# A change to a kernel

A Trainium2 kernel in raw Bass. Each change is traced through the code before it is run; then its result is given, and at the end why.

## The inputs

From the reference program:

~~~python
kernel_name = 'mk_seq_preln_d1_jaxref_r2_9c740d'
~~~

The reference program's inputs, by name, type and shape:

~~~text
L0_attn_x: float32 [8, 1024, 512]
L0_attn_W_DQ: float32 [512, 128]
L0_attn_W_UQ: float32 [128, 512]
L0_attn_W_QR: float32 [128, 256]
L0_attn_W_DKV: float32 [512, 128]
L0_attn_W_UK: float32 [128, 512]
L0_attn_W_UV: float32 [128, 512]
L0_attn_W_KR: float32 [512, 16]
L0_attn_W_O: float32 [512, 512]
L0_ffn_w_gate: float32 [1408, 512]
L0_ffn_w_up: float32 [1408, 512]
L0_ffn_w_down: float32 [512, 1408]
~~~

## The kernel

This version passes the check below. Parts that the changes do not touch are left out, as marked.

~~~python
from contextlib import ExitStack
import numpy as np
import concourse.bass as bass
from concourse import mybir
F32 = mybir.dt.float32
F32R = mybir.dt.float32r
I32 = mybir.dt.int32
U8 = mybir.dt.uint8
ALU = mybir.AluOpType
ACT = mybir.ActivationFunctionType
AX_X = mybir.AxisListType.X
P = 128
# ... lines 13 to 18 left out
NI = 4
GROUPS = HEADS // NI
# ... lines 21 to 36 left out
def own(eng, sem, count):
    eng.wait_ge(sem, count)
# ... lines 39 to 48 left out
def fp4_scales(dve, x, amax, scale, inv, sem, base):
    dve.tensor_reduce(amax, blocks_of(x), AX_X, ALU.max, apply_absolute_value=True).then_inc(sem, 1)
    own(dve, sem, base + 1)
    dve.tensor_scalar(scale, amax, SIXTH * MAGIC, MIN_SCALE * MAGIC, ALU.mult, ALU.max).then_inc(sem, 1)
    own(dve, sem, base + 2)
    dve.reciprocal(inv, scale).then_inc(sem, 1)
    own(dve, sem, base + 3)
# ... lines 56 to 60 left out
def fp4_half_scales(dve, x, amax, scale, inv, sem, base):
    dve.tensor_reduce(amax, blocks_of(x), AX_X, ALU.max, apply_absolute_value=True).then_inc(sem, 1)
    own(dve, sem, base + 1)
    dve.tensor_scalar(scale, amax, SIXTH / 2, MIN_SCALE / 2, ALU.mult, ALU.max).then_inc(sem, 1)
    own(dve, sem, base + 2)
    dve.reciprocal(inv, scale).then_inc(sem, 1)
    own(dve, sem, base + 3)
    dve.tensor_scalar(inv, inv, TIES / CODE_STEP, None, ALU.mult).then_inc(sem, 1)
def fp4_round(dve, y, big, tmp, sem, base):
    bits = big.bitcast(I32)
    dve.tensor_scalar(bits, bits, EXPONENT, TOP_MANTISSA, ALU.bitwise_and, ALU.bitwise_or).then_inc(sem, 1)
    own(dve, sem, base + 1)
    dve.scalar_tensor_tensor(out=tmp, in0=big, scalar=1.5, in1=y, op0=ALU.max, op1=ALU.add).then_inc(sem, 1)
    own(dve, sem, base + 2)
# ... lines 75 to 83 left out
class Front:
    def __init__(self, nc, ctx, t):
        def sb(name, shape, dt=F32):
            return ctx.enter_context(nc.sbuf_tensor("sb_" + name, shape, dt, side="right"))
        def sem(name):
            return ctx.enter_context(nc.semaphore(name))
# ... lines 90 to 121 left out
    def load_raw(self, sp, g):
        for k in range(2):
            sp.dma_start(self.kq_raw[:, k], self.t["kq"][k, bass.ds(g * NI, NI)].rearrange("i p t -> (i p) t")
                         ).then_inc(self.raw_loaded, 16)
    def load_queries(self, sp, g, done, qr):
        sp.dma_start(qr[:].bitcast(F32), self.t["rq"][bass.ds(g * NI, NI)].rearrange("i s f t -> (i s f) t")
# ... lines 128 to 133 left out
def projections(nc, t, B, front):
    with ExitStack() as ctx:
        def sb(name, shape, dt=F32):
            return ctx.enter_context(nc.sbuf_tensor("sb_" + name, shape, dt))
        def sem(name):
            return ctx.enter_context(nc.semaphore(name))
# ... lines 140 to 200 left out
        kq_v = t["kq"].rearrange("k (b m i) p t -> k b (i p) m t", m=GROUPS, i=NI)
# ... lines 202 to 215 left out
        def blocks(eng, body, peeled=1):
# ... lines 217 to 264 left out
            def body(n, b, half, last):
                def load_ahead(u):
                    if not (is_last(b) or half == 1 and isinstance(b, int) and b == B - 2):
                        sp.wait_ge(xin_free, (n + 2) * 2 + u + 1)
                        load_rows(b + 1 + half, 1 - half, u)
                cols = slice(half * BANK, (half + 1) * BANK)
                sp.wait_ge(rope_lo, n * 2 + 2 + 1)
                for s in range(2):
                    for copy in range(2):
                        sp.dma_start(t["kr"][s, b * 2 + copy, :, cols],
                                     kr_out[0:DR, half, s, :]).then_inc(stored[half], 16)
                for k, name in enumerate(("K1", "Q1")):
                    freed(sp, n, name)
                    sp.dma_start(kq_v[k, b, :, :, cols], kq_out[:, half, k]).then_inc(stored[half], 16)
                if not last:
                    sp.wait_ge(piece_ready, n + 1)
                    sp.dma_start(piece_in[:], t["w_all"][n + 1]).then_inc(piece_loaded, 16)
                if last:
                    return
                load_ahead(0)
                freed(sp, n, "V1")
                front.store_values(sp, b, half)
                load_ahead(1)
                sp.wait_ge(piece_done, n + 1)
                front.store_piece(sp, n)
                sp.wait_ge(rope_lo, n * 2 + 2 + 2)
                front.store_rope(sp, b, half)
                load_first_group(b, half)
            blocks(sp, body, 2)
        @block.gpsimd
        def _(pool):
# ... lines 296 to 298 left out
            def inverse_deviation(m):
# ... lines 300 to 303 left out
                own(pool, s_rstd, m * 2 + 2)
# ... lines 305 to 312 left out
            def body(n, b, half, last):
                for k, name in enumerate(("KR", "R")):
                    if name == "KR":
                        a, b_ = turned_kr[:, 0, :], turned_kr[:, 1, :]
                        hi, lo = kr_out[0:DR, half, 0, :], kr_out[0:DR, half, 1, :]
                    else:
                        a, b_ = turned[:, 0], turned[:, 1]
                        hi, lo = r_out[:, half, 0], r_out[:, half, 1]
                    (freed_last if last else freed)(pool, n, name)
                    pool.tensor_tensor(a, a, b_, ALU.add).then_inc(rope_sum, 1)
                    pool.wait_ge(rope_hi, n * 2 + k + 1)
                    pool.tensor_tensor(lo, a, hi, ALU.subtract).then_inc(rope_lo, 1)
                    if name == "KR" and not is_last(b):
                        inverse_deviation(n + 2)
# ... lines 327 to 354 left out
            def body(n, b, half, last):
                units = units_of(last)
                act.wait_ge(stored[half], b * STORES1 + STORES1)
                for name in units:
                    number = unit(n, units.index(name))
                    ps = ring[slot(units, name)]
                    if name[0] == "C":
                        act.wait_ge(ps_ready, number + 1)
                        act.copy(c_hi[:, int(name[1])], ps[:, 0]).then_inc(act_hi, 1)
                    elif name[0] == "X":
                        round_x(int(name[1]), number, slot(units, name))
                    elif name[0] in "KQ" and name != "KR":
                        k, m = "KQ".index(name[0]), int(name[1])
                        act.wait_ge(ps_ready, number + 1)
                        act.copy(kq_out[:, half, k, 2 * m:2 * m + 2, :], ps[:]).then_inc(act_free, 1)
                    elif name[0] == "V":
                        m = int(name[1])
                        act.wait_ge(ps_ready, number + 1)
                        act.copy(v_out[:, half, 2 * m:2 * m + 2, :], ps[:]).then_inc(act_free, 1)
                        if m == 1 and not is_last(b):
                            normalise(n + 2, 1)
                    if name == "Q1" and not is_last(b):
                        normalise(n + 2, 0)
                    if name == ("R" if last else "K1"):
                        act.wait_ge(rope_sum, n * 2 + 1)
                        act.copy(kr_out[0:DR, half, 0, :].bitcast(F32R), turned_kr[:, 0, :]).then_inc(rope_hi, 1)
                    if name == ("K1" if last else "V1"):
                        act.wait_ge(rope_sum, n * 2 + 2)
                        act.copy(r_out[:, half, 0].bitcast(F32R), turned[:, 0]).then_inc(rope_hi, 1)
            blocks(act, body)
        @block.vector
        def _(dve):
# ... lines 387 to 390 left out
            def row_stats(m):
# ... lines 392 to 395 left out
                own(dve, s_stat, m * 10 + 4)
# ... lines 397 to 399 left out
                own(dve, s_stat, m * 10 + 8)
# ... lines 401 to 403 left out
                dve.tensor_scalar(vareps[:], moments[:, :, 1], LN_EPS, None, ALU.add).then_inc(s_stat, 1)
            def rest_of_x(u, where, hi_count, free_count):
# ... lines 406 to 412 left out
                if u == 1:
                    own(dve, dve_free, free_count)
# ... lines 415 to 433 left out
            own(dve, s_wlo, 2)
            row_stats(1)
            y = blocks_of(piece_y[:])
            def quantise_first(n):
# ... lines 438 to 440 left out
                own(dve, piece_scaled, n * SCALES_STEPS + SCALES_STEPS)
# ... lines 442 to 444 left out
            def quantise_rest(n):
                own(dve, piece_ready, n + 1)
                dve.tensor_scalar(piece_big[:], piece_y[:], MAGIC, None, ALU.mult).then_inc(piece_magic, 1)
                own(dve, piece_magic, n + 1)
                fp4_round(dve, piece_y[:], piece_big[:], piece_tmp[:], piece_rounded, n * ROUND_STEPS)
                own(dve, piece_rounded, n * ROUND_STEPS + ROUND_STEPS)
                dve.tensor_tensor(y, y, spread(piece_scale[:], WP // QB), ALU.mult).then_inc(piece_done, 1)
            def body(n, b, half, last):
                units = units_of(last)
                his = [u for u in HI1 if u in units]
                for name in units:
                    number = unit(n, units.index(name))
                    ps = ring[slot(units, name)]
                    if name in HI1:
                        hi_count = n * len(HI1) + (2 + his.index(name) + 1)
                    if name[0] == "C":
                        k = int(name[1])
                        dve.wait_ge(act_hi, hi_count)
                        dve.tensor_tensor(c_lo[:, k], ps[:, 0], c_hi[:, k].bitcast(F32),
                                          ALU.subtract).then_inc(dve_free, 1)
                    elif name == "KR":
                        pos = slice(half * BANK, (half + 1) * BANK)
                        dve.wait_ge(ps_ready, number + 1)
                        dve.wait_ge(rope_lo, n * 2 + 1)
                        dve.tensor_tensor(turned_kr[:, 0, :], ps[0:DR, 0, :], rope[0:DR, 1, pos], ALU.mult)
                        dve.tensor_tensor(turned_kr[:, 1, :], ps[32:32 + DR, 0, :], rope[32:32 + DR, 3, pos],
                                          ALU.mult).then_inc(dve_free, 1)
                    elif name == "R":
                        pos = slice(half * BANK, (half + 1) * BANK)
                        dve.wait_ge(ps_ready, number + 1)
                        dve.wait_ge(rope_lo, n * 2 + 2)
                        dve.tensor_tensor(turned[:, 0], ps[:, 0, :].unsqueeze(1).to_broadcast([P, 2, BANK]),
                                          rope[:, 1:3, pos], ALU.mult)
                        dve.tensor_tensor(turned[:, 1], ps[:, 1, :].unsqueeze(1).to_broadcast([P, 2, BANK]),
                                          rope[:, 0:2, pos], ALU.mult).then_inc(dve_free, 1)
                        if not last:
                            quantise_rest(n)
                    elif name[0] == "X":
                        rest_of_x(int(name[1]), slot(units, name), hi_count,
                                  (n + 1) * len(FREED_BY_DVE) + (FREED_BY_DVE.index("X1") + 1))
                    if name == ("R" if last else "X1"):
                        if not is_last(b):
                            row_stats(n + 2)
                        quantise_first(n)
                        if last:
                            quantise_rest(n)
# ... lines 491 to 493 left out
        def _(pe):
# ... lines 495 to 510 left out
            def body(n, b, half, last):
                units = units_of(last)
                for place, name in enumerate(units):
                    number = unit(n, place)
                    ps = ring[slot(units, name)]
                    if place >= RING1:
                        before = units[place - RING1]
                        (freed_last if last and before in FREED_BY_DVE else freed)(pe, n, before)
                    else:
                        freed(pe, n - 1, UNITS1[place - RING1])
                    if name[0] == "X":
                        transposes(n + 1, int(name[1]), number, slot(units, name))
                        continue
                    xt = [(xt_hi[:, c, :], xt_lo[:, c, :]) for c in range(DC)]
                    ckv, cq = ((c_hi[:, k, :], c_lo[:, k, :]) for k in range(2))
                    if name[0] == "C":
                        if name == "C0":
                            pe.wait_ge(xt_done, n + 1)
                        k = 1 - int(name[1])
                        i = three(ps[:, 0, :], [(w(O_LAT + (2 * c + k) * P), xt[c]) for c in range(DC)])
                    elif name == "KR":
                        pe.wait_ge(s_wlo, 2)
                        i = three(ps[:, 0, :], [(w(O_KR + c * P), xt[c]) for c in range(DC)])
                    elif name[0] in "KQ":
                        if name in ("K0", "Q0") and not (last and name == "Q0"):
                            (freed_last if last else freed)(pe, n, "C0" if name == "K0" else "C1")
                        off, c = (O_UK, ckv) if name[0] == "K" else (O_UQ, cq)
                        for s in range(2):
                            i = three(ps[:, s, :], [(w(off + (2 * int(name[1]) + s) * P), c)])
                    elif name == "R":
                        if last:
                            freed_last(pe, n, "C1")
                        for k in range(2):
                            i = three(ps[:, k, :], [(w(O_QR + k * P), cq)])
                    else:
                        for s in range(2):
                            tok = slice((2 * int(name[1]) + s) * P, (2 * int(name[1]) + s + 1) * P)
                            i = three(ps[:, s, :], [((ckv[0][:, tok], ckv[1][:, tok]),
                                                     (w_hi[:, O_UV:O_QR], w_lo[:, O_UV:O_QR]))])
                    i.then_inc(ps_ready, 1)
            pe.wait_ge(s_wlo, 1)
            blocks(pe, body)
RING2 = 3
PROBS = 6
HALF = S // BANK
STEPS = [(half, j, max(0, P * (j - 4 * half))) for half in range(HALF) for j in range(4 * half + 4)]
NS = len(STEPS)
LOADS2 = 4 * 16
SUMS = [(4, 5), (6, 7)]
# ... lines 560 to 568 stand in the diff
FIRST_LATE = 28
LATE = {28: 7, 29: 8, 30: 9, 31: 10, 32: 2, 33: 1}
def slot_of(n):
    return LATE[n] if n >= FIRST_LATE else n % PREP_SLOTS
def used_in(n):
    return sum(slot_of(m) == slot_of(n) for m in range(n))
CHUNK = 2 * NI * S // P
class Ahead:
    def __init__(self, nc, ctx, t):
        def sb(name, shape, dt=F32):
            return ctx.enter_context(nc.sbuf_tensor("sb_" + name, shape, dt))
        def sem(name):
            return ctx.enter_context(nc.semaphore(name))
        self.ident = sb("ident3", [P, P])
        self.x1 = sb("x1", [P, 4, D])
        self.at_in = sb("at_in", [P, 2, GROUPS, P])
        self.inv_in = sb("inv_in", [P, GROUPS, P])
        self.chunk = sb("chunk", [P, CHUNK])
        self.stage = sb("stage", [P, PREP_SLOTS, D])
        self.wo_hi, self.wo_lo = (sb(f"wo_{x}", [P, GROUPS, D], F32R) for x in ("hi", "lo"))
        self.at_hi, self.at_lo = (sb(f"at_{x}", [P, GROUPS, P], F32R) for x in ("hi", "lo"))
        self.in_loaded = [sem(f"in_loaded{i}") for i in range(2)]
        self.x_loaded = [sem(f"ffn_x_loaded{i}") for i in range(2)]
        self.loads = [sem(f"prep_loaded{i}") for i in range(PREP_SLOTS + LATE_SLOTS)]
        self.pv_done = sem("pv_done")
        self.denoms_done = sem("denoms_done")
        self.ps_od = ctx.enter_context(nc.psum_tensor("ps_od", [P, 2, BANK], F32))
        self.s_id = sem("prep_ident")
        self.s_wo = sem("prep_wo")
        self.s_wo_hi = sem("prep_wo_hi")
        self.s_wo_lo = sem("prep_wo_lo")
        self.inv_loaded = sem("inv_loaded")
        self.at_divided = sem("at_divided")
        self.chunk_loaded = sem("chunk_loaded")
        self.chunk_inverted = sem("chunk_inverted")
        self.chunk_stored = sem("chunk_stored")
        self.at_rounded = sem("at_rounded")
        self.at_rest = sem("at_rest")
        self.at_v = t["at"].rearrange("(b g) p (j q) -> b j p g q", g=GROUPS, q=P)
        self.x_v = t["x"].rearrange("b (j p) d -> b j p d", p=P)
        self.dn, self.dinv = t["dn"], t["dinv"]
        self.inv_v = t["dinv"].rearrange("a p c -> (a p c)").rearrange("(b g i j q) -> b j i g q", g=GROUPS, i=NI, q=P,
                                                                      j=TILES)
        self.mats = [t["wq_all"].rearrange("a b c -> (a b c)")[m * F * D:(m + 1) * F * D]
                     .rearrange("(r c) -> r c", c=(D, D, F)[m]) for m in range(3)]
# ... lines 614 to 623 left out
    def load_inverse(self, sp, b, j):
        b, j = (b + 1, j - TILES) if j >= TILES else (b, j)
        for i in range(NI):
            sp.dma_start(self.inv_in[i * DH:(i + 1) * DH],
                         self.inv_v[b, j, i].unsqueeze(0).to_broadcast([DH, GROUPS, P])).then_inc(self.inv_loaded, 16)
    def divide_tile(self, pool, i, inverses, loads):
        pool.wait_ge(self.in_loaded[i], loads)
        pool.wait_ge(self.inv_loaded, inverses)
        at = self.at_in[:, i]
        pool.tensor_tensor(at, at, self.inv_in[:], ALU.mult).then_inc(self.at_divided, 1)
# ... lines 634 to 640 left out
        m, r, a, w = self.jobs[n]
        sp.dma_start(to[:, 0:w], self.mats[m][r * P:(r + 1) * P, a:a + w]).then_inc(self.loads[slot_of(n)], 16)
def attention(nc, t, B, front, ahead):
    with ExitStack() as ctx:
        def sb(name, shape, dt=F32):
            return ctx.enter_context(nc.sbuf_tensor("sb_" + name, shape, dt))
        def sem(name):
            return ctx.enter_context(nc.semaphore(name))
        scores = [ctx.enter_context(nc.psum_tensor(f"scores{i}", [P, 2, BANK], F32)) for i in range(RING2)]
        ps_o, ps_d = ahead.ps_od[:, 0, :], ahead.ps_od[:, 1, :]
        bound, ones, s_cst = front.bound, front.ones, front.s_cst
        split0 = [sb(f"{x}0", [P, S], F32R) for x in ("k_hi", "k_lo", "q_hi", "q_lo")]
        split1 = [sb(f"{x}1", [P, S], F32R) for x in ("k_hi", "k_lo", "q_hi", "q_lo")]
        low_probs = sb("probs", [P, PROBS - 2, NI, BANK])
        high_probs = front.r_out.rearrange("p h s c t -> p h (s c) t")
        k_hi, k_lo, q_hi, q_lo = ([split0[x], split1[x]] for x in range(4))
        kq_raw = front.kq_raw
        qr = [front.qr, sb("qr1", [P, S], F32R)]
        kr_hi = [front.kr_hi, sb("kr_hi1", [P, S], F32R)]
        kr_lo = [front.kr_lo, sb("kr_lo1", [P, S], F32R)]
        v_sb = [front.v, sb("v1", [P, S // P, P])]
        added = front.v_out
        o_sb = sb("o", [P, HALF, BANK])
        d_sb = sb("d", [P, BANK])
        WP = t["w_all"].shape[-1]
        w_in, w_sb, w_big, w_tmp = front.piece_in, front.piece_y, front.piece_big, front.piece_tmp
        w_amax, w_scale, w_inv = front.piece_amax, front.piece_scale, front.piece_inv
        w_loaded = sem("w_loaded2")
        w_scaled = sem("w_scaled")
        w_y = sem("w_y")
        w_magic = sem("w_magic")
        w_rounded = sem("w_rounded")
        w_done = sem("w_done")
        w_stored = sem("w_stored2")
        raw_loaded = front.raw_loaded
        raw_rounded = sem("raw_rounded")
        raw_split = sem("raw_split")
        loaded = front.loaded
        half_stored = STORES1 * (B + 1)
        sc_ready = sem("sc_ready")
        sc_free = sem("sc_free")
        clipped = sem("clipped")
        summed = sem("summed")
        pv_done = ahead.pv_done
        denoms_done = ahead.denoms_done
# ... lines 686 to 691 stand in the diff
        G2 = 2 * B
        def probs(k):
            k = k % PROBS
            return low_probs[:, k] if k < PROBS - 2 else high_probs[:, k - (PROBS - 2)]
        def groups(eng, body):
            body(0, 0, True, False)
            body(0, 1, False, False)
            if G2 > 2:
                with eng.Fori(1, G2 - 1, 1) as it2:
                    body(it2, 0, False, False)
                    body(it2, 1, False, False)
            body(G2 - 1, 0, False, False)
            body(G2 - 1, 1, False, True)
        def following(it2, s):
            return (it2, 1) if s == 0 else (it2 + 1, 0)
        def preceding(it2, s):
            return (it2, 0) if s == 1 else (it2 - 1, 1)
        def step_no(it2, s, k):
            return it2 * (2 * NS) + (s * NS + k)
        def half_no(it2, s, half):
            return it2 * 4 + (2 * s + half)
        def sums(it2, s, n):
            return it2 * (4 * len(SUMS)) + (s * len(SUMS) + n) * 2
        def denom_no(it2, s, n):
            return it2 * (2 * len(DENOMS)) + (s * len(DENOMS) + n)
        def totals(it2, s):
            return it2 * 4 + s * 2
        block = ctx.enter_context(nc.Block())
        @block.sync
        def _(sp):
            def load_raw(it2, s):
                g = it2 * 2 + s
                sp.wait_ge(raw_split, g * 2 + 2)
                front.load_raw(sp, g)
            def load(it2, s):
                g = it2 * 2 + s
                for hl, kr in enumerate((kr_hi, kr_lo)):
                    front.load_key(sp, hl, it2, loaded[s], kr[s])
                front.load_values(sp, g, loaded[s], v_sb[s])
                front.load_queries(sp, g, loaded[s], qr[s])
            def load_piece(it2):
                sp.dma_start(w_in[:], t["w_all"][2 * B + it2]).then_inc(w_loaded, 16)
            def store_piece(it2):
                sp.wait_ge(w_done, it2 + 1)
                sp.dma_start(t["wq_all"][2 * B + it2], w_sb[:]).then_inc(w_stored, 16)
            def store(it2, s, half):
# ... lines 738 to 746 left out
            load_raw(0, 1)
            load_piece(0)
            for h in range(HALF):
                sp.wait_ge(front.stored[h], half_stored)
            load(0, 1)
            def body(it2, s, first, last):
                if not first:
                    store(*preceding(it2, s), 1)
                    if not last:
                        sp.wait_ge(pv_done, step_no(it2, s, 0) + PROBS)
                        load(*following(it2, s))
                if s == 1 and not (isinstance(it2, int) and it2 == 0):
                    sp.wait_ge(ahead.chunk_stored, it2 * 16 + 16)
                    for h in range(HALF):
                        sp.wait_ge(d_stored[h], it2 * 32 + 16)
                    ahead.load_chunk(sp, it2 - 1)
                if not (isinstance(it2, int) and it2 == G2 - 1):
                    load_raw(it2 + 1, s)
                if last:
                    sp.dma_start(ahead.ident[:], t["ident"]).then_inc(ahead.s_id, 16)
                    sp.dma_start(ahead.x1[:], t["W_O"].rearrange("(c p) n -> p c n", p=P)).then_inc(ahead.s_wo, 16)
                    for h in range(HALF):
                        sp.wait_ge(at_stored[h], 16 * (GROUPS + 1))
                    ahead.load_tile(sp, 0, 0)
                    sp.wait_ge(ahead.chunk_stored, 4 * 16)
                    ahead.load_inverse(sp, 0, 0)
                    ahead.load_tile(sp, 0, 1)
                    for n in range(PREP_SLOTS):
                        ahead.load_job(sp, n, ahead.stage[:, n])
                    sp.wait_ge(ahead.at_divided, 1)
                    ahead.load_inverse(sp, 0, 1)
                store(it2, s, 0)
                if s == 1 and not (isinstance(it2, int) and it2 == 0):
                    sp.wait_ge(ahead.chunk_inverted, it2)
                    ahead.store_chunk(sp, it2 - 1)
                if s == 0:
                    if not (isinstance(it2, int) and it2 == G2 - 1):
                        sp.wait_ge(w_y, it2 + 1)
                        load_piece(it2 + 1)
                else:
                    store_piece(it2)
            groups(sp, body)
            sp.wait_ge(w_stored, 16 * (G2 + 1))
            for h in range(HALF):
                sp.wait_ge(at_stored[h], 16 * (2 * G2 + 1 - h))
                sp.wait_ge(d_stored[h], 16 * (2 * G2 + 1 - h))
# ... lines 793 to 798 stand in the diff
            act.sem_inc(sc_free, RING2)
            act.sem_inc(o_free, 1)
            act.sem_inc(d_free, 1)
            act.sem_inc(ahead.chunk_stored, 32)
            def round_raw(it2, s, k):
                act.wait_ge(raw_loaded, it2 * 64 + (s * 32 + 32))
                act.copy((k_hi, q_hi)[k][s][:], kq_raw[:, k]).then_inc(raw_rounded, 1)
            for h in range(HALF):
                act.sem_inc(at_stored[h], 16)
                act.sem_inc(d_stored[h], 16)
            act.sem_inc(w_stored, 16)
            def exponentials(it2, s, k, first, between=None):
                number = step_no(it2, s, k)
                off = STEPS[k][2]
                if first and PROBS - 2 <= k < PROBS:
                    act.wait_ge(front.stored[k - (PROBS - 2)], half_stored)
                act.wait_ge(pv_done, number + 1)
                if k >= PROBS and k - PROBS in DENOMS:
                    act.wait_ge(denoms_done, denom_no(it2, s, DENOMS.index(k - PROBS) + 1))
                if k < PROBS and k - PROBS + NS in DENOMS and not first:
                    act.wait_ge(denoms_done, denom_no(*preceding(it2, s), DENOMS.index(k - PROBS + NS) + 1))
                for n, x in enumerate(SUMS):
                    if k - PROBS in x:
# ... lines 822 to 827 stand in the diff
                                   scores[(2 * k + pair) % RING2][:, :, off:BANK], ACT.Exp,
                                   scale=SCALE).then_inc(sc_free, 1)
                    if pair == 0 and between is not None:
                        copy_out(*between)
            def copy_denominators(it2, s, half):
                act.wait_ge(denoms_done, denom_no(it2, s, len(DENOMS) if half else DENOMS_HALF))
                act.wait_ge(d_stored[1 - half], it2 * 32 + (s * 16 + 16 + 16 * half))
                act.copy(d_sb[:], ps_d).then_inc(d_free, 1)
            def copy_out(it2, s, half):
                act.wait_ge(pv_done, step_no(it2, s, NS if half else 4) + PROBS)
                act.wait_ge(at_stored[half], it2 * 32 + (s * 16 + 16))
                act.copy(o_sb[:, half, :], ps_o).then_inc(o_free, 1)
            round_raw(0, 0, 0)
            round_raw(0, 0, 1)
            exponentials(0, 0, 0, True)
            def body(it2, s, first, last):
                for k in range(NS):
                    between = None
                    if k == 0 and not first:
                        between = (*preceding(it2, s), 1)
                    if k == 4:
                        between = (it2, s, 0)
                    if k + 1 < NS:
                        exponentials(it2, s, k + 1, first, between)
                    elif not last:
                        exponentials(*following(it2, s), 0, False)
                    if k == 0 and not first:
                        copy_denominators(*preceding(it2, s), 1)
                    if k == DENOM_STEP:
                        copy_denominators(it2, s, 0)
                    if k in (1, 2) and not last:
                        round_raw(*following(it2, s), k - 1)
                    if k == 2 and s == 1:
                        act.wait_ge(w_y, it2 + 1)
                        act.mul(w_big[:], w_sb[:], MAGIC).then_inc(w_magic, 1)
                    if last and 7 <= k < 7 + GROUPS:
                        if k == 7:
                            act.wait_ge(ahead.s_wo, 16)
                        act.copy(ahead.wo_hi[:, k - 7], ahead.x1[:, k - 7]).then_inc(ahead.s_wo_hi, 1)
                    if last and k == 9:
                        act.wait_ge(ahead.at_divided, 1)
                        act.copy(ahead.at_hi[:], ahead.at_in[:, 0]).then_inc(ahead.at_rounded, 1)
            groups(act, body)
        @block.vector
        def _(dve):
            dve.wait_ge(s_cst, 3)
            def clip(it2, s, k):
                number = step_no(it2, s, k)
                half, j, off = STEPS[k]
                dve.wait_ge(sc_free, number * 2 + (2 + RING2))
                if j >= 4 * half:
                    pr = probs(k)[:, :, off:off + P]
                    i = dve.scalar_tensor_tensor(out=pr, in0=pr, scalar=P_MIN,
                                                 in1=bound[:].unsqueeze(1).to_broadcast([P, NI, P]),
# ... lines 882 to 885 left out
                if off_rest < BANK:
                    pr = probs(k)[:, :, off_rest:BANK]
                    i = dve.tensor_scalar(pr, pr, P_MAX, P_MIN, ALU.min, ALU.max)
                i.then_inc(clipped, 1)
            def add_up(it2, s, n, pair, first):
                a, b = SUMS[n]
                own(dve, clipped, step_no(it2, s, b) + 1)
                if not first:
                    dve.wait_ge(denoms_done, denom_no(it2, s, 0))
                heads = slice(2 * pair, 2 * pair + 2)
                dve.tensor_tensor(added[:, n, heads], probs(a)[:, heads], probs(b)[:, heads],
                                  ALU.add).then_inc(summed, 1)
            def add_sums(it2, s, pair):
                own(dve, summed, sums(it2, s, 1) + (pair + 1))
                heads = slice(2 * pair, 2 * pair + 2)
                dve.tensor_tensor(added[:, 0, heads], added[:, 0, heads], added[:, 1, heads], ALU.add).then_inc(total, 1)
# ... lines 902 to 913 left out
            def body(it2, s, first, last):
# ... lines 915 to 918 left out
                for k in range(NS):
                    if k + 1 < NS:
# ... lines 921 to 933 left out
                    elif k == 1 and s == 0:
                        own(dve, w_scaled, scaled + 1)
                        dve.tensor_scalar(w_scale[:], w_amax[:], SIXTH * MAGIC, MIN_SCALE * MAGIC, ALU.mult,
                                          ALU.max).then_inc(w_scaled, 1)
                    elif k == 4 and s == 1:
                        if not last:
                            rest_of_raw(*following(it2, s), 1)
                        own(dve, w_rounded, rounded + 1)
                        dve.scalar_tensor_tensor(out=w_tmp[:], in0=w_big[:], scalar=1.5, in1=w_sb[:], op0=ALU.max,
                                                 op1=ALU.add).then_inc(w_rounded, 1)
                    elif k == 2 and s == 0:
                        own(dve, w_scaled, scaled + 2)
                        dve.reciprocal(w_inv[:], w_scale[:]).then_inc(w_scaled, 1)
                    elif k == 10 and s == 1:
                        add_sums(it2, s, 1)
                        own(dve, w_rounded, rounded + 2)
                        dve.scalar_tensor_tensor(out=w_sb[:], in0=w_big[:], scalar=1.5, in1=w_tmp[:], op0=ALU.max,
                                                 op1=ALU.subtract, reverse1=True).then_inc(w_rounded, 1)
                    elif k == 3:
                        if not last:
                            rest_of_raw(*following(it2, s), 0)
                        own(dve, w_scaled, scaled + 3)
# ... lines 956 to 959 left out
                    elif k == 5:
                        add_up(it2, s, 0, 0, first)
                    elif k == 6:
                        add_up(it2, s, 0, 1, first)
                    elif k == 7:
                        add_up(it2, s, 1, 0, first)
                    elif k == 8:
                        add_up(it2, s, 1, 1, first)
# ... lines 968 to 974 left out
                    elif k == 11 and s == 0:
                        own(dve, w_scaled, scaled + 4)
                        if first:
                            dve.wait_ge(front.piece_stored, 16 * (2 * B + 1))
                        dve.wait_ge(w_stored, it2 * 16 + 16)
                        dve.tensor_tensor(w, blocks_of(w_in[:]), spread(w_inv[:], WP // QB), ALU.mult).then_inc(w_y, 1)
                    elif k == 11:
                        own(dve, w_rounded, rounded + 3)
                        dve.tensor_tensor(w, w, spread(w_scale[:], WP // QB), ALU.mult).then_inc(w_done, 1)
                    if last and k >= NS - GROUPS:
                        rest_of_wo(k - (NS - GROUPS))
            groups(dve, body)
        @block.tensor
        def _(pe):
            pe.sem_inc(pv_done, PROBS)
            pe.wait_ge(s_cst, 3)
            for n in range(WARM_UP):
                pe.matmul(ps_d[0:DH, 0:DH], ones[:], bound[:, 0:DH], start=True, stop=True)
            def score(it2, s, k):
                number = step_no(it2, s, k)
                half, j, off = STEPS[k]
                if k == 0:
                    pe.wait_ge(loaded[s], it2 * LOADS2 + LOADS2)
                    pe.wait_ge(raw_split, it2 * 4 + (s * 2 + 2 + 2))
                keys = slice(j * P, (j + 1) * P)
                queries = slice(half * BANK + off, (half + 1) * BANK)
                rounds = [(k_hi, q_hi), (k_lo, q_hi), (k_hi, q_lo), (kr_hi, qr), (kr_lo, qr)]
                pe.wait_ge(sc_free, number * 2 + 2)
                for n, (key, query) in enumerate(rounds):
                    for i in range(NI):
                        rows = slice(DH * i, DH * i + DH)
                        mm = pe.matmul(scores[(2 * k + i // 2) % RING2][:, i % 2, off:BANK], key[s][rows, keys],
                                       query[s][rows, queries], start=(n == 0), stop=(n == len(rounds) - 1))
                        if n == len(rounds) - 1 and i % 2 == 1:
                            mm.then_inc(sc_ready, 1)
            def weigh(it2, s, k):
                number = step_no(it2, s, k)
                half, j, off = STEPS[k]
                pe.wait_ge(clipped, number + 1)
                if j == 0:
                    pe.wait_ge(o_free, half_no(it2, s, half) + 1)
                last = j == 4 * half + 3
                for i in range(NI):
                    rows = slice(DH * i, DH * i + DH)
                    mm = pe.matmul(ps_o[rows, off:BANK], v_sb[s][:, j, rows], probs(k)[:, i, off:BANK],
                                   start=(j == 0), stop=last)
                mm.then_inc(pv_done, 1)
            def denominators(it2, s, k):
# ... lines 1023 to 1029 stand in the diff
                    src, off = probs(k), STEPS[k][2]
                start = n in (0, DENOMS_HALF)
                if start:
                    pe.wait_ge(d_free, half_no(it2, s, half) + 1)
                for i in range(NI):
                    mm = pe.matmul(ps_d[DH * i:DH * i + DH, off:BANK], ones[:], src[:, i, off:BANK], start=start,
                                   stop=n in (DENOMS_HALF - 1, len(DENOMS) - 1))
                mm.then_inc(denoms_done, 1)
            score(0, 0, 0)
            def body(it2, s, first, last):
                for k in range(NS):
                    if k + 1 < NS:
                        score(it2, s, k + 1)
                    elif not last:
                        score(*following(it2, s), 0)
                    if k > 0:
                        weigh(it2, s, k - 1)
                    elif not first:
                        weigh(*preceding(it2, s), NS - 1)
                        for x in DENOMS_NEXT:
                            denominators(*preceding(it2, s), x)
                    for x in DENOMS_AT.get(k, ()):
                        denominators(it2, s, x)
            groups(pe, body)
            weigh(G2 - 1, 1, NS - 1)
            for x in DENOMS_NEXT:
                denominators(G2 - 1, 1, x)
RING3 = 4
UNITS3 = ["WO", "HT0", "G0", "HT1", "G1", "G2", "XT", "DN"]
UNITS3_BEFORE = ["WO", "XT"]
UNITS3_FIRST = [u for u in UNITS3 if u not in ("HT0", "HT1", "DN")]
UNITS3_LAST = [u for u in UNITS3 if u not in ("WO", "XT")]
UNITS3_AFTER = ["HT0", "HT1", "DN"]
TILES = S // P
UNROLL3 = 4
PREP_SLOTS = 7
GATE_JOBS = 2 * FC
SLICES = [(0, 512), (512, 1024), (1024, F)]
HT_CHUNKS = [(0, 8), (8, FC)]
X_STEPS = SCALES_STEPS + 1 + ROUND_STEPS
def feed_forward(nc, t, B, ahead):
    with ExitStack() as ctx:
        def sb(name, shape, dt=F32):
            return ctx.enter_context(nc.sbuf_tensor("sb_" + name, shape, dt))
        def sem(name):
            return ctx.enter_context(nc.semaphore(name))
# ... lines 1076 to 1113 left out
        all_weighed = PROBS + B * GROUPS * NS
        all_denoms = B * GROUPS * len(DENOMS)
# ... lines 1116 to 1184 left out
        last_dn = t["dn"].rearrange("a p c -> (a p c)").rearrange("(g i q) -> g i q", i=NI, q=S)[B * GROUPS - 1, :, BANK:S]
# ... lines 1186 to 1259 left out
            def body(b, j):
                q, r = b * HALF + j // UNROLL3, j % UNROLL3
                if exists(q, r + 2):
                    sp.wait_ge(stored[(r + 2) % 4], count(q, (r + 2) // 4 * 4, 4, 16))
                    ahead.load_x(sp, b, j + 2)
                if exists(q, r + 3):
                    sp.wait_ge(ps_free, number(q, r, "WO") + RING3 + 1)
                    ahead.load_tile(sp, b, j + 3)
                if exists(q, r + 1):
                    store_x_scale(q, r + 1)
                    spread_x_scale(q, r + 1)
                for s in range(2):
                    spread_h_scale(q, r, s)
                if exists(q, r + 3):
                    sp.wait_ge(ahead.at_divided, count(q, r, 1, 3))
                    ahead.load_inverse(sp, b, j + 3)
                spread_h_scale(q, r, 2)
                if exists(q, r - 1):
                    store(b, j - 1)
                if isinstance(b, int) and (b, j) == (0, 1):
                    sp.wait_ge(ahead.chunk_inverted, 2 * B)
                    ahead.store_chunk(sp, 2 * B - 1)
                if isinstance(b, int) and (b, j) == (0, 2):
                    sp.wait_ge(ahead.chunk_stored, 16 * (2 * B + 2))
# ... lines 1284 to 1296 left out
        def _(pool):
# ... lines 1298 to 1305 left out
            def divide(q, r):
                ahead.divide_tile(pool, r % 2, count(q, r, 16 * NI, 16 * NI), count(q, r // 2 * 2, 8, 16))
# ... lines 1308 to 1310 left out
            def inverse_deviation(q, r):
# ... lines 1312 to 1315 left out
                own(pool, s_rstd, count(q, r, 3, 3))
# ... lines 1317 to 1325 left out
            def body(q, r):
                if exists(q, r + 1):
                    inverse_deviation(q, r + 1)
                hidden_y(q, r, 0)
                if exists(q, r + 2):
                    divide(q, r + 2)
                if flags(q, r)[0]:
                    pool.wait_ge(ps_ready, number(q, r, "G1") + 1)
                    pool.memset(h_codes[2], CONSTANT_BYTES).then_inc(constants, 1)
                hidden_y(q, r, 1)
                hidden_y(q, r, 2)
                if exists(q, r + 2):
                    rest_of_attention(q, r + 2)
            iterations(pool, body)
        @block.scalar
        def _(act):
# ... lines 1342 to 1406 left out
            def body(q, r):
                first = flags(q, r)[0]
# ... lines 1409 to 1413 left out
                if first:
# ... lines 1415 to 1418 left out
                if first:
# ... lines 1420 to 1424 left out
                if first:
# ... lines 1426 to 1430 left out
                if following and not first:
# ... lines 1432 to 1442 left out
                if first:
# ... lines 1444 to 1449 left out
        def _(dve):
# ... lines 1451 to 1454 left out
            def residual(q, r, it):
# ... lines 1456 to 1458 left out
                dve.tensor_tensor(x, ps[:, 0, :], x, ALU.add).then_inc(ps_free, 1)
                own(dve, ps_free, number(*it, "WO") + RING3 + 1)
                dve.bn_stats(stats[:], x).then_inc(ln_steps, 1)
                own(dve, ln_steps, count(q, r, 3, 1))
                dve.sem_inc(stats_seen, 1)
                dve.bn_aggr(moments[:], stats[:]).then_inc(ln_steps, 1)
                own(dve, ln_steps, count(q, r, 3, 2))
                dve.tensor_scalar(vareps[:], moments[:, 1:2], LN_EPS, None, ALU.add).then_inc(ln_steps, 1)
            def x_to_y(q, r):
# ... lines 1468 to 1470 left out
                own(dve, x_chain, n + SCALES_STEPS)
# ... lines 1472 to 1487 left out
            def hidden(q, r, s):
# ... lines 1489 to 1492 left out
                own(dve, ps_free, number(q, r, f"G{s}") + RING3 + 1)
# ... lines 1494 to 1519 left out
            def result(q, r):
                ps = read_out(q, r + 1, "DN")
                x = x1[:, r % 4, :]
                dve.tensor_tensor(x, ps[:, 0, :], x, ALU.add).then_inc(ps_free, 1)
# ... lines 1524 to 1540 left out
            def body(q, r):
                following = exists(q, r + 1)
                first = flags(q, r)[0]
# ... lines 1544 to 1547 left out
                if first:
# ... lines 1549 to 1554 left out
                if first:
# ... lines 1556 to 1560 left out
                if first:
# ... lines 1562 to 1565 left out
                if first:
# ... lines 1567 to 1581 left out
                if first:
# ... lines 1583 to 1664 left out
            def body(q, r):
                following = exists(q, r + 1)
                if following:
                    project(q, r + 1, (q, r))
                for s in range(3):
                    if s < 2 and exists(q, r - 1):
                        turn_hidden(q, r, s)
                    gate_up(q, r, s)
                if following:
                    turn_x(q, r + 1, (q, r))
                if exists(q, r - 1):
                    down(q, r - 1)
# ... lines 1677 to 1719 left out
~~~

## The check

Each version is built for the chip and then run in the instruction-level simulator with its race detector on. The run must end, and the outputs must be finite and agree with the reference within bounds. A version can fail by a data race, a semaphore race, a deadlock, NaN or inf, wrong values, a read of memory that it has not written, or a refusal by the build. The simulator fills memory that was never written with NaN and refuses most reads of bytes that still belong to an earlier tile.

## Change 1, to the kernel above

~~~diff
--- before.py
+++ after.py
@@ -560,9 +560,10 @@
 TOTAL_STEP = NS - 1
 WARM_UP = 32
 TOTAL = "total"
-DENOMS = [0, 1, 2, 3, 8, 9, 10, 11, TOTAL]
-DENOMS_AT = {3: [0], 4: [1], 5: [2], 6: [3], 9: [8], 11: [9]}
-DENOMS_NEXT = [10, 11, TOTAL]
+DENOMS = [0, 1, 2, 3, TOTAL, 9, 10, 11]
+DENOMS_AT = {3: [0], 4: [1], 5: [2], 6: [3]}
+FIFTH = 8
+DENOMS_NEXT = [TOTAL, 9, 10, 11]
 DENOMS_HALF = 4
 DENOM_STEP = 6
 LATE_SLOTS = 4
@@ -686,6 +687,9 @@
         o_free = sem("o_free")
         d_free = sem("d_free")
         total = sem("total")
+        fifth_added = sem("fifth_added")
+        sums_seen = sem("sums_seen")
+        passed = sb("passed", [P, 1])
         at_stored = [sem(f"at_stored{h}") for h in range(HALF)]
         d_stored = [sem(f"d_stored{h}") for h in range(HALF)]
         dn_v = t["dn"].rearrange("a p c -> (a p c)").rearrange("(g i q) -> g i q", i=NI, q=S)
@@ -793,6 +797,15 @@
             sp.wait_ge(ahead.chunk_stored, 16 * (G2 + 1))
         @block.gpsimd
         def _(pool):
+            pool.memset(passed[:], 0.0).then_inc(sums_seen, 1)
+            pool.wait_ge(sums_seen, 1)
+            def body(it2, s, first, last):
+                pool.wait_ge(clipped, step_no(it2, s, FIFTH) + 1)
+                pool.wait_ge(total, totals(it2, s) + 2)
+                own(pool, sums_seen, it2 * 2 + (s + 1))
+                pool.tensor_tensor(passed[:], passed[:], passed[:], ALU.add).then_inc(sums_seen, 1)
+                pool.dma_start(added[:, 0], probs(FIFTH), accum_op=ALU.add).then_inc(fifth_added, 16)
+            groups(pool, body)
             ahead.divide_tile(pool, 0, 16 * NI, 16)
         @block.scalar
         def _(act):
@@ -822,6 +835,9 @@
                         act.wait_ge(summed, sums(it2, s, n + 1))
                     if k - PROBS + NS in x and not first:
                         act.wait_ge(summed, sums(*preceding(it2, s), n + 1))
+                if k - PROBS + NS == FIFTH and not first:
+                    before = preceding(it2, s)
+                    act.wait_ge(fifth_added, before[0] * 32 + (before[1] * 16 + 16))
                 for pair in range(2):
                     act.wait_ge(sc_ready, number * 2 + (pair + 1))
                     act.activation(probs(k)[:, 2 * pair:2 * pair + 2, off:BANK],
@@ -1023,7 +1039,7 @@
                 n = DENOMS.index(k)
                 half = int(n >= DENOMS_HALF)
                 if k == TOTAL:
-                    pe.wait_ge(total, totals(it2, s) + 2)
+                    pe.wait_ge(fifth_added, it2 * 32 + (s * 16 + 16))
                     src, off = added[:, 0], 0
                 else:
                     pe.wait_ge(clipped, step_no(it2, s, k) + 1)
~~~

### Trace

1. The hunks in order.
 - Constants: DENOMS shrinks from 9 entries to 8, TOTAL moves to index 4, 8 leaves; DENOMS_AT loses 9 and 11; FIFTH = 8; DENOMS_NEXT becomes [TOTAL, 9, 10, 11].
 - Attention names: semaphores `fifth_added`, `sums_seen`; SBUF tensor `passed` [P, 1].
 - GpSimd: a memset, then per group waits on `clipped`, `total`, `sums_seen`, a small add, and an accumulating DMA from `probs(FIFTH)` into `added[:, 0]`; all of it placed before `ahead.divide_tile`.
 - ScalarE: a wait on `fifth_added` before slot 2 is rewritten.
 - TensorE: TOTAL waits on `fifth_added` instead of `total`.

2. Constants. STEPS gives k = 0..3 for half 0 and k = 4..11 for half 1, so NS = 12. Steps 4 to 8 have off 0; steps 9, 10, 11 have 128, 256, 384. TOTAL at n = 4 gets `start`, `src, off = added[:, 0], 0`, so the starting matmul covers all 512 columns, and 9, 10, 11 accumulate on sub-ranges. The Trainium skill on PSUM says the first matmul of a group must clear the bits; that first matmul is now TOTAL. The issue order 0, 1, 2, 3, TOTAL, 9, 10, 11 equals the index order, so `denoms_done` counts match: 8 per group, with `denom_no` and `all_denoms` both using `len(DENOMS)`.

3. `d_free` for TOTAL. In group 0 half 1 the wait is for 2: one initial increment plus the half 0 copy at ScalarE k = 6. That copy waits for 4 denominators, issued at TensorE k = 3..6. The count closes.

4. Slot reuse. Can probs(8), slot 2, be overwritten while the DMA reads it? Its next writer is exp k = 2 of the following group, where `k - PROBS + NS` = 8. It waits for `before[0] * 32 + (before[1] * 16 + 16)`: 16 for group 0, 32 for group 1. `pv_done` for step 14 waits for 15 = 6 + 9, so step 8 is weighed too. Slot 3 (step 9) waits on index 5 + 1 = 6 denominators. Both are held.

5. `added[:, 0]`. The DMA follows `total` at 2 per group, so both sum halves are written; TOTAL reads after 16 more of `fifth_added`. The next group's `add_up` waits `denom_no(it2, s, 0)`, all 8 of the earlier group, so the DMA of group g+1 cannot be issued before that of group g has landed, and one semaphore for all of them is unambiguous. The accumulate runs from GpSimd, which the Trainium skill on DMA requires for accumulation, and both sides are [P, 4, 512].

6. `passed`. The memset raises `sums_seen` to 1; group g waits for g + 1 and raises it to g + 2. The wait precedes the add, so the read of `passed` sees finished bytes. Growth is 4 bytes per partition before padding.

7. Neighbours on the GpSimd queue. Before the change its program in this block was only `ahead.divide_tile(pool, 0, 16 * NI, 16)`, which could run as soon as its loads arrived. It now stands after `groups(pool, body)`, hence after the wait of the last group: `pool.wait_ge(total, totals(it2, s) + 2)` with it2 = G2 - 1, s = 1. Does anything inside that last group wait for `divide_tile`?

8. Yes, in two places. SyncE in the last body waits `sp.wait_ge(ahead.at_divided, 1)` before `store(it2, s, 0)`. ScalarE, at the end of k = 9, has `act.wait_ge(ahead.at_divided, 1)`. At that point ScalarE has run `exponentials(it2, s, k + 1, ...)` for k + 1 = 10. Exponential 11 is issued only at k = 10, behind this wait.

9. What does the second `total` increment of the last group need? `elif k == 10 and s == 1:` on VectorE calls `add_sums(it2, s, 1)`, the second of the two. Ahead of that chain in the same trip stands `if k + 1 < NS:`, whose body is left out. The chain with `elif k == 10` must belong to a later `if`, since k + 1 < 12 already holds at k = 10. The printed test has the same shape as the look-ahead on the other two engines, score(k+1) on TensorE and exponentials(k+1) on ScalarE, so at k = 10 it clips step 11.

10. `clip(it2, s, 11)` waits `sc_free >= number * 2 + (2 + RING2)`. `sc_free` starts at 3 and rises by 2 per exponential step, so for step number N the wait of 2N + 5 needs both pairs of step N. For step 11 that means exponential 11 complete. VectorE cannot reach `add_sums(..., 1)` before ScalarE passes k = 9.

11. The cycle in the last group: ScalarE at k = 9 waits for `at_divided` 1; GpSimd reaches `divide_tile` only after `total` = 4(G2 - 1) + 4; VectorE issues that increment at k = 10 after clip 11; clip 11 waits for exponential 11; exponential 11 is behind ScalarE's k = 9 wait. `at_divided` has no other printed increment at this stage, and no initial `sem_inc` for it appears in the changed block or the printed ScalarE start-up lines.

12. Could the first group's passes break the cycle? No: `total` is counted per group, and the last group's threshold needs its own two increments. Could the `clipped` wait be the tighter one? Step 8 is clipped at VectorE k = 7, before the blockage, so only `total` matters. Earlier groups have no `at_divided` wait, because both waits sit under `last`; they run through.

13. Remaining place: in the final group the matmul of step 9 now follows the last `weigh`. Whether a later phase reuses those bytes depends on left-out lines, and the run would stop before that point.

14. Weighing. The data accesses, counts and accumulation order close. The queue position of `divide_tile` behind the last group's `total` wait closes a loop through ScalarE and VectorE on every schedule. The one unprinted link is the body under `if k + 1 < NS:`, and the twin structure of the other engines supports the reading. The forecast is a hang in the last group.

Verdict before the run: it deadlocks (chance of passing: 7 in 100).

### Result

The version deadlocked.

~~~text
DeadlockException: Deadlock detected!
simulate(): machine quiescent with 28 timeline(s) still parked — deadlock:
  core 0 I-1924: parked on SemWait { wait: SyncWait { sync_type: semaphore, id: 157, ant_name: Some("at_divided"), wait_mode: sem_ge_imm, wait_value: Some(1), wait_reg: None }, receive_overhead_ns: 0 }
  core 0 I-1998: parked on SemWait { wait: SyncWait { sync_type: semaphore, id: 178, ant_name: Some("total"), wait_mode: sem_ge_imm, wait_value: Some(64), wait_reg: None }, receive_overhead_ns: 8 }
  core 0 I-2817: parked on SemWait { wait: SyncWait { sync_type: semaphore, id: 157, ant_name: Some("at_divided"), wait_mode: sem_ge_imm, wait_value: Some(1), wait_reg: None }, receive_overhead_ns: 8 }
  core 0 I-3379: parked on SemWait { wait: SyncWait { sync_type: semaphore, id: 173, ant_name: Some("sc_free"), wait_mode: sem_ge_imm, wait_value: Some(771), wait_reg: None }, receive_overhead_ns: 7 }
  core 0 I-5750: parked on SemWait { wait: SyncWait { sync_type: semaphore, id: 174, ant_name: Some("clipped"), wait_mode: sem_ge_imm, wait_value: Some(384), wait_reg: None }, receive_overhead_ns: 29 }
[cut]
~~~

## Trying a fix

Steps 7 to 11 found this: the two `at_divided` waits are the last group's, `total` 64 is 4(G2 - 1) + 4 with G2 = 16, and `sc_free` 771 is 2 * 383 + 5. `divide_tile` must precede GpSimd's last `total` wait. The message is cut.

~~~diff
--- before.py
+++ after.py
@@ -801,4 +801,6 @@
             pool.wait_ge(sums_seen, 1)
             def body(it2, s, first, last):
+                if last:
+                    ahead.divide_tile(pool, 0, 16 * NI, 16)
                 pool.wait_ge(clipped, step_no(it2, s, FIFTH) + 1)
                 pool.wait_ge(total, totals(it2, s) + 2)
@@ -807,5 +809,4 @@
                 pool.dma_start(added[:, 0], probs(FIFTH), accum_op=ALU.add).then_inc(fifth_added, 16)
             groups(pool, body)
-            ahead.divide_tile(pool, 0, 16 * NI, 16)
         @block.scalar
         def _(act):
~~~

In the last trip the division needs only loads that SyncE issues before its own `at_divided` wait, and those rest on earlier groups, whose accumulating DMAs are already issued. The cycle opens and no count or space changes. The remaining risk is a fault the hang hid: the last DMA reads slot 2, and step 9's matmul reads slot 3, after the last `weigh`, so a left-out writer guarded by `pv_done` alone would race. Chance of passing: 66 in 100.

The patched version passed the check.

The pass confirms that the cycle is gone, and no race was reported for the slots the forecast feared; the patched version was not run on a chip. The patch cures the fault, keeps the whole change, and gives up only that the last group's add and DMA may start before the division. The forecast's "the last DMA reads slot 2 ... after the last `weigh`" is too strong: both follow clip 11, in either order.

## Why change 1 failed

The rule comes from the code: an engine runs its queue in order, so an increment comes no earlier than every wait placed ahead of it. Before the change `divide_tile` stood alone in GpSimd's program here and waited only for SyncE's loads. A chip would hang too, since the Trainium skill on debugging hangs lists an unsatisfiable set of semaphore waits as a cause (not run).

The trace in hindsight. The forecast of a deadlock was right, and step 11 decided it. Steps 9 and 10 rested on the left-out body under `if k + 1 < NS:`; the `sc_free` value 771 supports that reading, since it is the wait of step 383, k = 11 of the last group. Step 13's doubt about later reuse of slot bytes was not settled by the deadlock; the patched version keeps that order and passed.

To carry over. When waits are added ahead of an existing instruction on an engine's queue, list who waits for that instruction's increment, and check whether the new waits can be met before those waiters go on.
